# A change to a kernel

A Trainium2 kernel in Tile for eight cores. Each change is traced through the code before it is run; then its result is given, and at the end why.

## The inputs

From the reference program:

~~~python
kernel_name = 'mk_seq_postln_d1_jaxref_r8_63c4c4'
~~~

The reference program's inputs, by name, type and shape, before any split over the cores:

~~~text
L0_attn_x: bfloat16 [32, 256, 128]
L0_attn_W_kv: bfloat16 [128, 32]
L0_attn_g_kv: bfloat16 [32]
L0_attn_W_kdec: bfloat16 [32, 128]
L0_attn_W_vdec: bfloat16 [32, 128]
L0_attn_W_q: bfloat16 [128, 64]
L0_attn_W_qdec: bfloat16 [64, 128]
L0_attn_W_krope: bfloat16 [128, 512]
L0_attn_W_qrope: bfloat16 [64, 512]
L0_attn_W_o: bfloat16 [128, 128]
L0_ffn_gate_w: bfloat16 [8, 128]
L0_ffn_w1: bfloat16 [8, 128, 512]
L0_ffn_b1: bfloat16 [8, 512]
L0_ffn_w2: bfloat16 [8, 512, 128]
L0_ffn_b2: bfloat16 [8, 128]
~~~

## The kernel

This version passes the check below.

~~~python
import contextlib
import numpy as np
import concourse.bass as bass
import concourse.tile as tile
from concourse import mybir
AF = mybir.ActivationFunctionType
ALU = mybir.AluOpType
AX = mybir.AxisListType
F32 = mybir.dt.float32
BF = mybir.dt.bfloat16
H16 = mybir.dt.float16
I32 = mybir.dt.int32
ET = mybir.EngineType
NB = 4
T = 256
D = 128
NH = 16
E = 8
HID = 512
NT = 8
SCALE = 1.0 / np.sqrt(np.float32(40.0))
Z_LO = 2.0 ** -80
Z_HI = 2.0 ** 80
F16_LIM = 4.0e9
def input_shard_spec():
    return {"L0_attn_x": (("core_a", "core_b", "hbm"), None, None)}
FILL = 3
def run(gen):
    for _ in gen:
        pass
def _tables():
    inv = 1.0 / 10000.0 ** (np.arange(0, 32, 2, dtype=np.float32) / 32)
    fr = np.outer(np.arange(T, dtype=np.float32), inv).astype(np.float32)
    c, s = np.cos(fr).T, np.sin(fr).T
    cos = np.tile(np.concatenate([c, c], 0), (4, 1))
    sin = np.tile(np.concatenate([-s, s], 0), (4, 1))
    rows = np.arange(128)
    jm = np.stack([((rows % 32) // 8 == j) for j in range(4)], 1).astype(np.float32)
    tri = np.where(np.arange(256)[None, :] <= rows[:, None], 0.0, -1.0e30)
    tri2 = np.where(np.arange(256)[None, :] <= rows[:, None] + 128, 0.0, -1.0e30)
    tab = np.concatenate([cos, sin], 1).astype(np.float16)
    return tab, jm, np.concatenate([tri, tri2], 1).astype(np.float32)
def kernel(tc, ins, outs):
    nc = tc.nc
    V, A, G, P, S = nc.vector, nc.scalar, nc.gpsimd, nc.tensor, nc.sync
    out = outs[0]
    i_ = {k.replace("L0_attn_", "").replace("L0_ffn_", ""): v for k, v in ins.items()}
    tab_np, jm_np, tri_np = _tables()
    tab_d = nc.inline_tensor(tab_np, name="rope_tab")
    jm_d = nc.inline_tensor(jm_np, name="jm_tab")
    tri_d = nc.inline_tensor(tri_np, name="tri_tab")
    with (
        tc.tile_pool(name="const", bufs=1) as cp,
        tc.tile_pool(name="work", bufs=3) as wp,
        tc.tile_pool(name="pt", bufs=6) as ptp,
        tc.tile_pool(name="psS", bufs=2, space=bass.MemoryType.PSUM) as psS,
        tc.tile_pool(name="psM", bufs=3, space=bass.MemoryType.PSUM) as psM,
        tc.tile_pool(name="psV", bufs=1, space=bass.MemoryType.PSUM) as psV,
        contextlib.ExitStack() as order,
    ):
        order.enter_context(tc.manual_schedule(engines={ET.PE, ET.Activation, ET.DVE}))
        pool_order = contextlib.ExitStack()
        pool_order.enter_context(tc.manual_schedule(engines={ET.Pool}))
        def const(shape, dt, name):
            return cp.tile(shape, dt, name=name)
        one1 = const([128, 1], F32, "one1")
        V.memset(one1[:], 1.0)
        dmy = const([128, 1], F32, "dmy")
        eyb = const([128, 128], BF, "eyb")
        V.memset(eyb[:], 1.0)
        G.affine_select(out=eyb[:], in_=eyb[:], pattern=[[1, 128]], compare_op=ALU.is_equal, fill=0.0, base=0, channel_multiplier=-1)
        eyh = const([128, 128], H16, "eyh")
        V.tensor_copy(out=eyh[:], in_=eyb[:])
        mhalf = const([128, 2], F32, "mhalf")
        V.memset(mhalf[:], -0.5)
        wz = const([128, 512], BF, "wz")
        V.memset(wz[:], 0.0)
        wt = psV.tile([128, 512], F32, name="pv")
        def warm(n):
            for _ in range(n):
                P.matmul(wt[:], lhsT=wz[:, 0:128], rhs=wz[:], start=True, stop=True)
        warm(5)
        xs = [const([128, 2, D], BF, f"xs{b}") for b in range(NB)]
        xv = i_["x"].rearrange("b (h p) d -> b p h d", p=128)
        tab = const([128, 512], H16, "tab")
        jm = const([128, 4], F32, "jm")
        wq = const([128, 128], BF, "wq")
        wkv = const([128, 32], BF, "wkv")
        wkr = const([128, 512], BF, "wkr")
        wqr = const([128, 512], BF, "wqr")
        wqd = const([128, 128], BF, "wqd")
        wkd = const([32, 256], BF, "wkd")
        gkv = const([32, 1], BF, "gkv")
        wo = const([128, 128], BF, "wo")
        gw = const([8, 128], BF, "gw")
        b2 = const([8, 128], BF, "b2")
        w1 = const([128, E, HID], BF, "w1")
        w1b = const([128, E, HID], BF, "w1b")
        w2 = const([128, E, 4, D], BF, "w2")
        V.memset(wq[:, 64:128], 0.0)
        V.memset(wqr[64:128, :], 0.0)
        G.memset(wqd[64:128, :], 0.0)
        S.dma_start(out=xs[0][:], in_=xv[0])
        A.dma_start(out=wq[:, 0:64], in_=i_["W_q"][:, :])
        A.dma_start(out=wkr[:], in_=i_["W_krope"][:, :])
        S.dma_start(out=tab[:], in_=tab_d[:, :])
        A.dma_start(out=wqr[0:64, :], in_=i_["W_qrope"][:, :])
        S.dma_start(out=wkv[:], in_=i_["W_kv"][:, :])
        S.dma_start(out=gkv[:], in_=i_["g_kv"].rearrange("(c o) -> c o", o=1))
        S.dma_start(out=wkd[:, 0:128], in_=i_["W_kdec"][:, :])
        S.dma_start(out=wkd[:, 128:256], in_=i_["W_vdec"][:, :])
        S.dma_start(out=wqd[0:64, :], in_=i_["W_qdec"][:, :])
        S.dma_start(out=jm[:], in_=jm_d[:, :])
        A.activation(out=dmy[:], in_=one1[:], func=AF.Exp)
        for b in range(1, NB):
            S.dma_start(out=xs[b][:], in_=xv[b])
        S.dma_start(out=wo[:], in_=i_["W_o"][:, :])
        S.dma_start(out=gw[:], in_=i_["gate_w"][:, :])
        S.dma_start(out=b2[:], in_=i_["b2"][:, :])
        zro_d = nc.inline_tensor(np.zeros((1, E * HID // 2), np.float32), name="zero_row")
        S.dma_start(out=w1b[0:1, :, :].bitcast(F32), in_=zro_d.rearrange("o (e h) -> o e h", e=E))
        w1row = i_["w1"][:, 0:1, :].rearrange("e o h -> o e h")
        for g in range(2):
            es = slice(4 * g, 4 * g + 4)
            S.dma_start(out=w1[1:128, es, :], in_=i_["w1"][es, 1:128, :].rearrange("e d h -> d e h"))
            S.dma_start(out=w1[0:1, es, :], in_=i_["b1"][es].rearrange("(o e) h -> o e h", o=1))
            S.dma_start(out=w1b[1:128, es, :], in_=w1row[:, es, :].broadcast_to([127, 4, HID]))
            S.dma_start(out=w2[:, es, :, :], in_=i_["w2"][es].rearrange("e (c p) d -> p e c d", p=128))
        wkrot = const([128, 16, 2, 16], BF, "wkrot")
        wqrot = const([128, 16, 2, 16], BF, "wqrot")
        for src, rot, eng in ((wkr, wkrot, A), (wqr, wqrot, G)):
            sr = src.rearrange("p (n h d) -> p n h d", n=16, h=2)
            for h in range(2):
                if eng is A:
                    A.copy(out=rot[:, :, h, :], in_=sr[:, :, 1 - h, :])
                else:
                    G.tensor_copy(out=rot[:, :, h, :], in_=sr[:, :, 1 - h, :])
        wk_p = wkr.rearrange("p (j c) -> p j c", j=4)
        wq_p = wqr.rearrange("p (j c) -> p j c", j=4)
        wk_r = wkrot[:].rearrange("p (j i) h d -> p j (i h d)", j=4)
        wq_r = wqrot[:].rearrange("p (j i) h d -> p j (i h d)", j=4)
        gkf = const([32, 1], F32, "gkf")
        G.tensor_scalar(out=gkf[:], in0=gkv[:], scalar1=float(np.sqrt(32.0)), scalar2=None, op0=ALU.mult)
        wkd2 = const([32, 256], BF, "wkd2")
        G.tensor_scalar(out=wkd2[:, 0:128].rearrange("p (i j d) -> p i j d", i=4, j=4), in0=wkd[:, 0:128].rearrange("p (j i d) -> p i j d", i=4, j=4), scalar1=gkf[:, 0:1], scalar2=None, op0=ALU.mult)
        G.tensor_scalar(out=wkd2[:, 128:256], in0=wkd[:, 128:256], scalar1=gkf[:, 0:1], scalar2=None, op0=ALU.mult)
        wqd2 = const([128, 128], BF, "wqd2")
        G.tensor_copy(out=wqd2[:].rearrange("p (i j d) -> p i j d", i=4, j=4), in_=wqd.rearrange("p (j i d) -> p i j d", i=4, j=4))
        xT = [const([128, T], BF, f"xT{b}") for b in range(NB)]
        Va = [const([128, 2, NH, 9], BF, f"Va{b}") for b in range(NB)]
        kvnT = [const([32, T], H16, f"kvnT{b}") for b in range(NB)]
        on = [const([128, 2, NH, 8], BF, f"on{b}") for b in range(NB)]
        zall = const([128, NB, 2, NH], F32, "zall")
        x1 = [const([128, 2, D], H16, f"x1{b}") for b in range(NB)]
        x1T = [const([128, T], H16, f"x1T{b}") for b in range(NB)]
        GRP = ((0, 1), (2,), (3,))
        where = {b: (c, 2 * i) for c, bs in enumerate(GRP) for i, b in enumerate(bs)}
        Gt = [const([128, 2 * len(bs), E], F32, f"Gt{c}") for c, bs in enumerate(GRP)]
        GT = [const([8, 256 * len(bs)], BF, f"GT{c}") for c, bs in enumerate(GRP)]
        lg = [const([128, 2 * len(bs), E], F32, f"lg{c}") for c, bs in enumerate(GRP)]
        acc = [const([128, 2, D], F32, f"acc{b}") for b in range(NB)]
        for b in range(NB):
            G.memset(Va[b][:, :, :, 8:9], 1.0)
        def prep(b):
            st = state[b] = {}
            pt = psM.tile([128, 512], BF, name="m")
            for t in range(2):
                P.transpose(pt[:, 128 * t:128 * t + 128], xs[b][:, t, :], eyb[:])
            A.copy(out=xT[b][:], in_=pt[:, 0:256])
            yield
            st["qcT"] = q_prep(b, H16, wp)
            pk = psM.tile([128, 512], F32, name="m")
            for t in range(2):
                P.matmul(pk[:, 32 * t:32 * t + 32], lhsT=xT[b][:, 128 * t:128 * t + 128], rhs=wkv[:], start=True, stop=True)
            ms = wp.tile([128, 2], F32, name="ms")
            kv = wp.tile([128, 2, 32], F32, name="kv")
            sqj = wp.tile([128, 2, 32], F32, name="sqj")
            for t in range(2):
                A.activation(out=sqj[:, t, :], in_=pk[:, 32 * t:32 * t + 32], func=AF.Square, accum_out=ms[:, t:t + 1])
            A.copy(out=kv[:].rearrange("p t c -> p (t c)"), in_=pk[:, 0:64])
            yield
            rs = wp.tile([128, 2], F32, name="rs")
            G.tensor_scalar(out=ms[:], in0=ms[:], scalar1=32e-6, scalar2=None, op0=ALU.add)
            G.tensor_tensor(out=rs[:], in0=ms[:], in1=mhalf[:], op=ALU.pow)
            kvn = wp.tile([128, 2, 32], H16, name="kvn")
            G.tensor_tensor(out=kvn[:], in0=kv[:], in1=rs[:].unsqueeze(2).broadcast_to([128, 2, 32]), op=ALU.mult)
            yield
            yield
            pt = psM.tile([128, 512], H16, name="m")
            for t in range(2):
                P.transpose(pt[0:32, 128 * t:128 * t + 128], kvn[:, t, :], eyh[:])
            A.copy(out=kvnT[b][:], in_=pt[0:32, 0:256])
            yield
            st["QKc"], st["KcM"] = content(b, H16, wp, st["qcT"])
            yield
            pv = psM.tile([128, 512], F32, name="m")
            for t in range(2):
                P.matmul(pv[:, 128 * t:128 * t + 128], lhsT=kvnT[b][:, 128 * t:128 * t + 128], rhs=wkd2[:, 128:256], start=True, stop=True)
            A.copy(out=Va[b][:, :, :, 0:8], in_=pv[:, 0:256].rearrange("p (t h d) -> p t h d", t=2, h=NH))
        def q_prep(b, dt, pool):
            pq = psM.tile([128, 512], F32, name="m")
            P.matmul(pq[:, 0:256], lhsT=wq[:], rhs=xT[b][:], start=True, stop=True)
            qcT = pool.tile([128, T], dt, name="qcT")
            A.copy(out=qcT[:], in_=pq[:, 0:256])
            return qcT
        def content(b, dt, pool, qcT):
            pc = psM.tile([128, 512], F32, name="m")
            P.matmul(pc[:, 0:256], lhsT=wqd2[:], rhs=qcT[:], start=True, stop=True)
            P.matmul(pc[:, 256:512], lhsT=wkd2[:, 0:128], rhs=kvnT[b][:], start=True, stop=True)
            QKc = pool.tile([128, 512], dt, name="QKc")
            A.copy(out=QKc[:], in_=pc[:])
            KcM = pool.tile([128, 4, T], dt, name="KcM")
            for j in range(4):
                V.tensor_scalar(out=KcM[:, j, :], in0=QKc[:, 256:512], scalar1=jm[:, j:j + 1], scalar2=None, op0=ALU.mult)
            return QKc, KcM
        def rope_part(b, j, n, ra, qcT):
            wp_, wr_, rhs = ((wk_p, wk_r, xT[b]), (wq_p, wq_r, qcT))[n]
            p = psM.tile([128, 512], F32, name="m")
            P.matmul(p[:, 0:256], lhsT=wp_[:, j], rhs=rhs[:], start=True, stop=True)
            P.matmul(p[:, 256:512], lhsT=wr_[:, j], rhs=rhs[:], start=True, stop=True)
            V.tensor_tensor(out=ra[:, n, :, :].rearrange("p a t -> p (a t)"), in0=p[:], in1=tab[:], op=ALU.mult)
        def rope_add(kq, ra):
            V.tensor_tensor(out=kq[:], in0=ra[:, :, 0, :], in1=ra[:, :, 1, :], op=ALU.add)
        def rope(b, j, dt, pool, qcT):
            ra = pool.tile([128, 2, 2, T], dt, name="ra")
            for n in range(2):
                rope_part(b, j, n, ra, qcT)
            kq = pool.tile([128, 2, T], dt, name="kq")
            rope_add(kq, ra)
            return kq
        def finish_batch(b, po):
            pos = wp.tile([128, 2, NH, 9], F32, name="pos")
            V.tensor_copy(out=pos[:], in_=po)
            yield
            G.tensor_copy(out=zall[:, b, :, :], in_=pos[:, :, :, 8])
            rz = wp.tile([128, 2, NH], F32, name="rz")
            V.reciprocal(out=rz[:], in_=pos[:, :, :, 8])
            G.tensor_tensor(out=on[b][:], in0=pos[:, :, :, 0:8], in1=rz[:].unsqueeze(3).broadcast_to([128, 2, NH, 8]), op=ALU.mult)
            yield
            yield
        def new_po():
            pvt = psV.tile([128, 512], F32, name="pv")
            return pvt[:, 0:288].rearrange("p (q h d) -> p q h d", q=2, h=NH)
        state = {}
        steps = [(b, j) for b in range(NB) for j in range(4)]
        kqs, sts, pts, pos_ = {}, {}, {}, {}
        def scores(g):
            b, j, ip = g // 8, (g // 2) % 4, g % 2
            kq, QKc, KcM = kqs[g // 2], state[b]["QKc"], state[b]["KcM"]
            st = psS.tile([128, 2, 512], F32, name="S")
            for (k0, q0, n, c0) in ((0, 0, 256, 0), (128, 128, 128, 256)):
                for kk, qq, first in ((kq[:, 0, :], kq[:, 1, :], True), (KcM[:, j, :], QKc[:, 0:256], False)):
                    for u in range(2):
                        r = slice(32 * (2 * ip + u), 32 * (2 * ip + u) + 32)
                        P.matmul(st[:, u, c0:c0 + n], lhsT=kk[r, k0:k0 + 128], rhs=qq[r, q0:q0 + n], start=first, stop=not first)
            for _ in range(FILL):
                P.matmul(st[:, 0, 384:512], lhsT=eyb[:], rhs=eyb[:], start=True, stop=True)
            sts[g] = st
        def softmax_exp(g):
            st = sts.pop(g)
            pt = ptp.tile([128, 2, 3, 128], BF, name="PT")
            A.activation(out=pt[:].rearrange("p u a q -> p u (a q)"), in_=st[:, :, 0:384], func=AF.Exp, scale=float(SCALE))
            dg = pt[:, :, 0:3:2, :]
            G.affine_select(out=dg, in_=dg, pattern=[[0, 2], [0, 2], [1, 128]], compare_op=ALU.is_ge, fill=0.0, base=0, channel_multiplier=-1)
            pts[g] = pt
        def values(g):
            b, j, ip = g // 8, (g // 2) % 4, g % 2
            if g % 8 == 0:
                pos_[b] = new_po()
            pt, po = pts.pop(g), pos_[b]
            for u in range(2):
                h = 4 * j + 2 * ip + u
                P.matmul(po[:, 0, h, :], lhsT=pt[:, u, 0, :], rhs=Va[b][:, 0, h, :], start=True, stop=True)
                P.matmul(po[:, 1, h, :], lhsT=pt[:, u, 1, :], rhs=Va[b][:, 0, h, :], start=True, stop=False)
                P.matmul(po[:, 1, h, :], lhsT=pt[:, u, 2, :], rhs=Va[b][:, 1, h, :], start=False, stop=True)
        def attn_slow(b, sp, tri):
            qcT = q_prep(b, BF, sp)
            QKc, KcM = content(b, BF, sp, qcT)
            po = new_po()
            for j in range(4):
                kq = rope(b, j, BF, sp, qcT)
                for i in range(4):
                    h = 4 * j + i
                    r = slice(32 * i, 32 * i + 32)
                    for q in range(2):
                        n = 128 * (q + 1)
                        sps = psM.tile([128, 512], F32, name="m")
                        qs = slice(128 * q, 128 * q + 128)
                        P.matmul(sps[:, 0:n], lhsT=kq[r, 1, qs], rhs=kq[r, 0, 0:n], start=True, stop=False)
                        P.matmul(sps[:, 0:n], lhsT=QKc[r, qs], rhs=KcM[r, j, 0:n], start=False, stop=True)
                        sm = sp.tile([128, 256], F32, name="sm")
                        V.tensor_tensor(out=sm[:, 0:n], in0=sps[:, 0:n], in1=tri[:, 256 * q:256 * q + n], op=ALU.add)
                        mx = sp.tile([128, 1], F32, name="mx")
                        V.tensor_reduce(out=mx[:], in_=sm[:, 0:n], op=ALU.max, axis=AX.X)
                        V.tensor_scalar(out=sm[:, 0:n], in0=sm[:, 0:n], scalar1=mx[:, 0:1], scalar2=None, op0=ALU.subtract)
                        pe = sp.tile([128, 256], BF, name="pe")
                        A.activation(out=pe[:, 0:n], in_=sm[:, 0:n], func=AF.Exp, scale=float(SCALE))
                        ptt = psM.tile([128, 512], BF, name="m")
                        for c in range(q + 1):
                            P.transpose(ptt[:, 128 * c:128 * c + 128], pe[:, 128 * c:128 * c + 128], eyb[:])
                        pts = sp.tile([128, 256], BF, name="pts")
                        V.tensor_copy(out=pts[:, 0:n], in_=ptt[:, 0:n])
                        for c in range(q + 1):
                            P.matmul(po[:, q, h, :], lhsT=pts[:, 128 * c:128 * c + 128], rhs=Va[b][:, c, h, :], start=(c == 0), stop=(c == q))
            run(finish_batch(b, po))
        def layernorm(src, dst, eng):
            st = wp.tile([128, 2, 6], F32, name="bst")
            mv = wp.tile([128, 2, 2], F32, name="bmv")
            for t in range(2):
                V.bn_stats(out=st[:, t, :], in_=src[:, t, :])
            for t in range(2):
                V.bn_aggr(out=mv[:, t, :], in_=st[:, t, :])
            yield
            rs = wp.tile([128, 2], F32, name="brs")
            ve = wp.tile([128, 2], F32, name="bve")
            G.tensor_scalar(out=ve[:], in0=mv[:, :, 1], scalar1=1e-5, scalar2=None, op0=ALU.add)
            G.tensor_tensor(out=rs[:], in0=ve[:], in1=mhalf[:], op=ALU.pow)
            if eng is V:
                yield
            for t in range(2):
                eng.tensor_scalar(out=dst[:, t, :], in0=src[:, t, :], scalar1=mv[:, t, 0:1], scalar2=rs[:, t:t + 1], op0=ALU.subtract, op1=ALU.mult)
        def post(b):
            c, o = where[b]
            pt = psM.tile([128, 512], BF, name="m")
            for t in range(2):
                P.transpose(pt[:, 128 * t:128 * t + 128], on[b][:, t, :, :].rearrange("p h d -> p (h d)"), eyb[:])
            oT = wp.tile([128, 256], BF, name="oT")
            A.copy(out=oT[:], in_=pt[:, 0:256])
            yield
            pa = psM.tile([128, 512], F32, name="m")
            for t in range(2):
                P.matmul(pa[:, 128 * t:128 * t + 128], lhsT=oT[:, 128 * t:128 * t + 128], rhs=wo[:], start=True, stop=True)
            r = wp.tile([128, 2, D], F32, name="r")
            V.tensor_tensor(out=r[:], in0=pa[:, 0:256].rearrange("p (t d) -> p t d", t=2), in1=xs[b][:], op=ALU.add)
            yield from layernorm(r[:], x1[b][:], G)
            yield
            yield
            px = psM.tile([128, 512], H16, name="m")
            for t in range(2):
                P.transpose(px[:, 128 * t:128 * t + 128], x1[b][:, t, :], eyh[:])
            A.copy(out=x1T[b][:], in_=px[:, 0:256])
            G.memset(x1T[b][0:1, :], 1.0)
            yield
            pg = psM.tile([128, 512], F32, name="m")
            for t in range(2):
                P.matmul(pg[:, 8 * t:8 * t + 8], lhsT=x1T[b][:, 128 * t:128 * t + 128], rhs=gwT[:], start=True, stop=True)
            V.tensor_copy(out=lg[c][:, o:o + 2, :].rearrange("p t e -> p (t e)"), in_=pg[:, 0:16])
            yield
        def gates(c):
            nt = 2 * len(GRP[c])
            top = wp.tile([128, nt, 8], F32, name="top")
            for t in range(nt):
                V.max(out=top[:, t, :], in_=lg[c][:, t, :])
            ls = wp.tile([128, nt, E], F32, name="ls")
            V.tensor_tensor(out=ls[:], in0=lg[c][:], in1=top[:, :, 0:1].broadcast_to([128, nt, E]), op=ALU.subtract)
            mk = wp.tile([128, nt, E], F32, name="mk")
            V.tensor_tensor(out=mk[:], in0=lg[c][:], in1=top[:, :, 1:2].broadcast_to([128, nt, E]), op=ALU.is_ge)
            th = wp.tile([128, nt, E], F32, name="th")
            A.activation(out=th[:], in_=ls[:], func=AF.Tanh, scale=0.5)
            yield
            yield
            num = wp.tile([128, nt, E], F32, name="num")
            V.tensor_scalar(out=num[:], in0=th[:], scalar1=1.0, scalar2=None, op0=ALU.add)
            den = wp.tile([128, nt, E], F32, name="den")
            V.tensor_scalar(out=den[:], in0=th[:], scalar1=-1.0, scalar2=1.0, op0=ALU.mult, op1=ALU.add)
            V.reciprocal(out=den[:], in_=den[:])
            ex = wp.tile([128, nt, E], F32, name="ex")
            V.tensor_tensor(out=ex[:], in0=num[:], in1=den[:], op=ALU.mult)
            me = wp.tile([128, nt, E], F32, name="me")
            V.tensor_tensor(out=me[:], in0=mk[:], in1=ex[:], op=ALU.mult)
            s8 = wp.tile([128, nt], F32, name="s8")
            V.tensor_reduce(out=s8[:], in_=ex[:], op=ALU.add, axis=AX.X)
            s2 = wp.tile([128, nt], F32, name="s2")
            V.tensor_reduce(out=s2[:], in_=me[:], op=ALU.add, axis=AX.X)
            dn = wp.tile([128, nt], F32, name="dn")
            V.scalar_tensor_tensor(out=dn[:], in0=s8[:], scalar=1e-9, in1=s2[:], op0=ALU.mult, op1=ALU.add)
            rc = wp.tile([128, nt], F32, name="rc")
            V.reciprocal(out=rc[:], in_=dn[:])
            V.tensor_tensor(out=Gt[c][:], in0=me[:], in1=rc[:].unsqueeze(2).broadcast_to([128, nt, E]), op=ALU.mult)
            gb = wp.tile([128, nt, E], BF, name="gb")
            G.tensor_copy(out=gb[:], in_=Gt[c][:])
            yield
            pgt = psM.tile([128, 512], BF, name="m")
            for t in range(nt):
                P.transpose(pgt[0:8, 128 * t:128 * t + 128], gb[:, t, :], eyb[:])
            A.copy(out=GT[c][:], in_=pgt[0:8, 0:128 * nt])
            yield
            for b in GRP[c]:
                o = 128 * where[b][1]
                pb = psM.tile([128, 512], F32, name="m")
                for t in range(2):
                    P.matmul(pb[:, 128 * t:128 * t + 128], lhsT=GT[c][:, o + 128 * t:o + 128 * t + 128], rhs=b2[:], start=True, stop=True)
                V.tensor_tensor(out=acc[b][:], in0=pb[:, 0:256].rearrange("p (t d) -> p t d", t=2), in1=x1[b][:], op=ALU.add)
            yield
        phs, hTs = {}, {}
        def ffn_up(n):
            b, e = n // 8, n % 8
            ph = psS.tile([128, 2, 512], F32, name="S")
            for k in range(4):
                P.matmul(ph[:, k // 2, 256 * (k % 2):256 * (k % 2) + 256], lhsT=w1p[e][:, 128 * k:128 * k + 128], rhs=x1T[b][:], start=True, stop=True)
            phs[n] = ph
        def ffn_gelu(n, pool):
            ph = phs.pop(n)
            hT = pool.tile([128, 4, 256], BF, name="hT")
            A.activation(out=hT[:].rearrange("p k t -> p (k t)"), in_=ph[:].rearrange("p k t -> p (k t)"), func=AF.Gelu)
            hTs[n] = hT
        def ffn_down(n):
            b, e = n // 8, n % 8
            c, o = where[b]
            hT = hTs.pop(n)
            py = psM.tile([128, 512], F32, name="m")
            for t in range(2):
                for k in range(4):
                    P.matmul(py[:, 128 * t:128 * t + 128], lhsT=hT[:, k, 128 * t:128 * t + 128], rhs=w2[:, e, k, :], start=(k == 0), stop=(k == 3))
            for t in range(2):
                V.scalar_tensor_tensor(out=acc[b][:, t, :], in0=py[:, 128 * t:128 * t + 128], scalar=Gt[c][:, o + t, e:e + 1], in1=acc[b][:, t, :], op0=ALU.mult, op1=ALU.add)
        ov = out.rearrange("(r c) (h p) d -> c h p r d", r=8, p=128)
        def send(b):
            fin = const([128, 2, D], BF, f"fin{b}")
            yield from layernorm(acc[b][:], fin[:], V)
            every = const([128, 8, 2 * D], BF, f"every{b}")
            with tc.collective(replica_groups=[list(range(8))], shared_outs=[every[:]], sems=1) as cc:
                (recv,) = cc.sems
                inc = cc.remote_dma_broadcast_einops(every[:], fin[:].rearrange("p t d -> p (t d)"), remote_sem=recv, repeat="R p f -> S p R f")
                cc.wait_inc(recv, inc, acquire=[every[:]])
            for h in range(2):
                S.dma_start(out=ov[b, h], in_=every[:, :, 128 * h:128 * h + 128])
        gwT = const([128, 8], H16, "gwT")
        w1p = [const([128, HID], BF, f"w1p{e}") for e in range(E)]
        def late_consts():
            gw2 = const([8, 128], F32, "gw2")
            G.tensor_copy(out=gw2[:], in_=gw[:])
            gw3 = const([8, 128], H16, "gw3")
            G.tensor_scalar(out=gw3[:], in0=gw2[:], scalar1=gw2[:, 0:1], scalar2=None, op0=ALU.subtract)
            yield
            pgw = psM.tile([128, 512], H16, name="m")
            P.transpose(pgw[:, 0:8], gw3[:], eyh[0:8, 0:8])
            A.copy(out=gwT[:], in_=pgw[:, 0:8])
            yield
        def make_w1p(e):
            V.tensor_tensor(out=w1p[e][:], in0=w1[:, e, :], in1=w1b[:, e, :], op=ALU.subtract)
        ss = const([128, 8], F32, "ss")
        okt = const([128, 130], F32, "okt")
        def guard():
            sq = const([128, 512], F32, "sq")
            onesf = const([128, 128], F32, "onesf")
            V.memset(onesf[:], 1.0)
            V.memset(ss[:], 0.0)
            for b in range(NB):
                A.activation(out=sq[:, 0:256], in_=xs[b][:].rearrange("p a b -> p (a b)"), func=AF.Square, accum_out=ss[:, b:b + 1])
                yield
            A.activation(out=sq[:], in_=wkr[:], func=AF.Square, accum_out=ss[:, 4:5])
            yield
            A.activation(out=sq[:, 0:64], in_=wq[:, 0:64], func=AF.Square, accum_out=ss[:, 5:6])
            A.activation(out=sq[0:64, :], in_=wqr[0:64, :], func=AF.Square, accum_out=ss[0:64, 6:7])
            yield
            A.activation(out=sq[0:64, 0:128], in_=wqd[0:64, :], func=AF.Square, accum_out=ss[0:64, 7:8])
            yield
            psg = psM.tile([128, 512], F32, name="m")
            P.matmul(psg[:, 0:8], lhsT=onesf[:], rhs=ss[:], start=True, stop=True)
            fr = const([128, 8], F32, "fr")
            V.tensor_copy(out=fr[:], in_=psg[:, 0:8])
            xx = const([128, 2], F32, "xx")
            V.tensor_reduce(out=xx[:, 0:1], in_=ss[:, 0:4], op=ALU.add, axis=AX.X)
            V.tensor_tensor(out=xx[:, 1:2], in0=fr[:, 6:7], in1=fr[:, 7:8], op=ALU.add)
            V.tensor_scalar(out=fr[:, 4:6], in0=fr[:, 4:6], scalar1=xx[:, 0:1], scalar2=2.0, op0=ALU.mult, op1=ALU.mult)
            V.tensor_tensor(out=fr[:, 5:6], in0=fr[:, 5:6], in1=xx[:, 1:2], op=ALU.mult)
            V.tensor_scalar(out=okt[:, 128:130], in0=fr[:, 4:6], scalar1=F16_LIM, scalar2=None, op0=ALU.is_le)
        def flags():
            t1 = wp.tile([128, 128], F32, name="t1")
            zf = zall[:].rearrange("p b a h -> p (b a h)")
            V.tensor_scalar(out=t1[:], in0=zf, scalar1=Z_LO, scalar2=None, op0=ALU.is_ge)
            V.scalar_tensor_tensor(out=okt[:, 0:128], in0=zf, scalar=Z_HI, in1=t1[:], op0=ALU.is_le, op1=ALU.mult)
            okr = wp.tile([128, 1], F32, name="okr")
            V.tensor_reduce(out=okr[:], in_=okt[:], op=ALU.add, axis=AX.X)
            yield
            pf = psM.tile([128, 512], F32, name="m")
            P.matmul(pf[0:1, 0:1], lhsT=okr[:], rhs=one1[:], start=True, stop=True)
            V.tensor_scalar(out=flag[:], in0=pf[0:1, 0:1], scalar1=float(128 * 130), scalar2=None, op0=ALU.not_equal)
        def after_attention(b):
            yield from finish_batch(b, pos_[b])
            yield from post(b)
            if b == GRP[where[b][0]][-1]:
                yield from gates(where[b][0])
        flag = const([1, 1], I32, "flag")
        live = []
        def advance():
            for g in list(live):
                if next(g, True):
                    live.remove(g)
        ras = {}
        def rope_slot(s_, n):
            if s_ >= len(steps):
                return
            b, j = steps[s_]
            if n == 0:
                ras[s_] = wp.tile([128, 2, 2, T], H16, name="ra")
            rope_part(b, j, n, ras[s_], state[b]["qcT"])
            if n == 1:
                kqs[s_] = wp.tile([128, 2, T], H16, name="kq")
                rope_add(kqs[s_], ras[s_])
        g0 = prep(0)
        next(g0)
        warm(1)
        next(g0)
        warm(1)
        rope_slot(0, 0)
        warm(1)
        rope_slot(0, 1)
        warm(2)
        next(g0)
        next(g0)
        next(g0)
        warm(2)
        rope_slot(1, 0)
        next(g0)
        warm(3)
        rope_slot(1, 1)
        for _ in g0:
            pass
        warm(3)
        scores(0)
        NG = 8 * NB
        LAG = 2
        for g in range(NG):
            b = g // 8
            if g % 8 == 0 and b + 1 < NB:
                live.append(prep(b + 1))
            if g + 1 < NG:
                scores(g + 1)
            softmax_exp(g)
            rope_slot(g // 2 + 2, g % 2)
            if g >= LAG:
                values(g - LAG)
                if (g - LAG) % 8 == 7:
                    live.append(after_attention((g - LAG) // 8))
            if g == 9:
                live.append(late_consts())
            if g == 12:
                live.append(guard())
            if g >= 16 and g % 2 == 0:
                make_w1p((g - 16) // 2)
            advance()
        pool_order.close()
        def expert_slots(n0, n1, pool, extra):
            ffn_up(n0)
            for n in range(n0, n1):
                if n + 1 < n1:
                    ffn_up(n + 1)
                ffn_gelu(n, pool)
                if n > n0:
                    ffn_down(n - 1)
                extra(n)
            ffn_down(n1 - 1)
        def extra_a(n):
            if n < LAG:
                values(NG - LAG + n)
                if n == LAG - 1:
                    live.append(after_attention(NB - 1))
            if n == LAG + 3:
                live.append(flags())
            advance()
        expert_slots(0, 16, wp, extra_a)
        while live:
            advance()
        bad = nc.values_load(flag[0:1, 0:1], min_val=0, max_val=1)
        with tc.If(bad != 0):
            with tc.tile_pool(name="slow", bufs=1) as sp:
                tri = sp.tile([128, 512], F32, name="tri")
                S.dma_start(out=tri[:], in_=tri_d[:, :])
                for b in range(NB):
                    attn_slow(b, sp, tri)
                    run(post(b))
                for c in range(len(GRP)):
                    run(gates(c))
                expert_slots(0, 16, sp, lambda n: None)
        def extra_b(n):
            if n in (16, 18, 25):
                live.append(send({16: 0, 18: 1, 25: 2}[n]))
            advance()
        expert_slots(16, 32, wp, extra_b)
        live.append(send(3))
        while live:
            advance()
~~~

## The check

Each version is built for the chip and then run in the instruction-level simulator with its race detector on. The run must end, and the outputs must be finite and agree with the reference within bounds. A version can fail by a data race, a semaphore race, a deadlock, NaN or inf, wrong values, a read of memory that it has not written, or a refusal by the build. The simulator fills memory that was never written with NaN and refuses most reads of bytes that still belong to an earlier tile. Tile gives a tile its slot at its first write; tiles of one tag take their slots in the order in which the code first writes them, while other ready work may be reordered; a deadlock over slots is found when the kernel is built.

## Change 1, to the kernel above

~~~diff
--- before.py
+++ after.py
@@ -24,7 +24,7 @@
 F16_LIM = 4.0e9
 def input_shard_spec():
     return {"L0_attn_x": (("core_a", "core_b", "hbm"), None, None)}
-FILL = 3
+FILL = 6
 def run(gen):
     for _ in gen:
         pass
@@ -153,7 +153,7 @@
         zall = const([128, NB, 2, NH], F32, "zall")
         x1 = [const([128, 2, D], H16, f"x1{b}") for b in range(NB)]
         x1T = [const([128, T], H16, f"x1T{b}") for b in range(NB)]
-        GRP = ((0, 1), (2,), (3,))
+        GRP = ((0,), (1,), (2,), (3,))
         where = {b: (c, 2 * i) for c, bs in enumerate(GRP) for i, b in enumerate(bs)}
         Gt = [const([128, 2 * len(bs), E], F32, f"Gt{c}") for c, bs in enumerate(GRP)]
         GT = [const([8, 256 * len(bs)], BF, f"GT{c}") for c, bs in enumerate(GRP)]
@@ -229,13 +229,10 @@
             rope_add(kq, ra)
             return kq
         def finish_batch(b, po):
-            pos = wp.tile([128, 2, NH, 9], F32, name="pos")
-            V.tensor_copy(out=pos[:], in_=po)
-            yield
-            G.tensor_copy(out=zall[:, b, :, :], in_=pos[:, :, :, 8])
             rz = wp.tile([128, 2, NH], F32, name="rz")
-            V.reciprocal(out=rz[:], in_=pos[:, :, :, 8])
-            G.tensor_tensor(out=on[b][:], in0=pos[:, :, :, 0:8], in1=rz[:].unsqueeze(3).broadcast_to([128, 2, NH, 8]), op=ALU.mult)
+            V.tensor_copy(out=zall[:, b, :, :], in_=po[:, :, :, 8])
+            V.reciprocal(out=rz[:], in_=zall[:, b, :, :])
+            V.tensor_tensor(out=on[b][:], in0=po[:, :, :, 0:8], in1=rz[:].unsqueeze(3).broadcast_to([128, 2, NH, 8]), op=ALU.mult)
             yield
             yield
         def new_po():
@@ -303,7 +300,7 @@
                         for c in range(q + 1):
                             P.matmul(po[:, q, h, :], lhsT=pts[:, 128 * c:128 * c + 128], rhs=Va[b][:, c, h, :], start=(c == 0), stop=(c == q))
             run(finish_batch(b, po))
-        def layernorm(src, dst, eng):
+        def layernorm(src, dst):
             st = wp.tile([128, 2, 6], F32, name="bst")
             mv = wp.tile([128, 2, 2], F32, name="bmv")
             for t in range(2):
@@ -315,10 +312,10 @@
             ve = wp.tile([128, 2], F32, name="bve")
             G.tensor_scalar(out=ve[:], in0=mv[:, :, 1], scalar1=1e-5, scalar2=None, op0=ALU.add)
             G.tensor_tensor(out=rs[:], in0=ve[:], in1=mhalf[:], op=ALU.pow)
-            if eng is V:
-                yield
-            for t in range(2):
-                eng.tensor_scalar(out=dst[:, t, :], in0=src[:, t, :], scalar1=mv[:, t, 0:1], scalar2=rs[:, t:t + 1], op0=ALU.subtract, op1=ALU.mult)
+            yield
+            yield
+            for t in range(2):
+                V.tensor_scalar(out=dst[:, t, :], in0=src[:, t, :], scalar1=mv[:, t, 0:1], scalar2=rs[:, t:t + 1], op0=ALU.subtract, op1=ALU.mult)
         def post(b):
             c, o = where[b]
             pt = psM.tile([128, 512], BF, name="m")
@@ -329,11 +326,12 @@
             yield
             pa = psM.tile([128, 512], F32, name="m")
             for t in range(2):
-                P.matmul(pa[:, 128 * t:128 * t + 128], lhsT=oT[:, 128 * t:128 * t + 128], rhs=wo[:], start=True, stop=True)
+                P.matmul(pa[:, 128 * t:128 * t + 128], lhsT=xT[b][:, 128 * t:128 * t + 128], rhs=eyb[:], start=True, stop=False)
+                P.matmul(pa[:, 128 * t:128 * t + 128], lhsT=oT[:, 128 * t:128 * t + 128], rhs=wo[:], start=False, stop=True)
             r = wp.tile([128, 2, D], F32, name="r")
-            V.tensor_tensor(out=r[:], in0=pa[:, 0:256].rearrange("p (t d) -> p t d", t=2), in1=xs[b][:], op=ALU.add)
-            yield from layernorm(r[:], x1[b][:], G)
-            yield
+            A.copy(out=r[:].rearrange("p t d -> p (t d)"), in_=pa[:, 0:256])
+            yield
+            yield from layernorm(r[:], x1[b][:])
             yield
             px = psM.tile([128, 512], H16, name="m")
             for t in range(2):
@@ -355,6 +353,7 @@
             V.tensor_tensor(out=ls[:], in0=lg[c][:], in1=top[:, :, 0:1].broadcast_to([128, nt, E]), op=ALU.subtract)
             mk = wp.tile([128, nt, E], F32, name="mk")
             V.tensor_tensor(out=mk[:], in0=lg[c][:], in1=top[:, :, 1:2].broadcast_to([128, nt, E]), op=ALU.is_ge)
+            yield
             th = wp.tile([128, nt, E], F32, name="th")
             A.activation(out=th[:], in_=ls[:], func=AF.Tanh, scale=0.5)
             yield
@@ -380,6 +379,7 @@
             gb = wp.tile([128, nt, E], BF, name="gb")
             G.tensor_copy(out=gb[:], in_=Gt[c][:])
             yield
+            yield
             pgt = psM.tile([128, 512], BF, name="m")
             for t in range(nt):
                 P.transpose(pgt[0:8, 128 * t:128 * t + 128], gb[:, t, :], eyb[:])
@@ -415,16 +415,25 @@
             for t in range(2):
                 V.scalar_tensor_tensor(out=acc[b][:, t, :], in0=py[:, 128 * t:128 * t + 128], scalar=Gt[c][:, o + t, e:e + 1], in1=acc[b][:, t, :], op0=ALU.mult, op1=ALU.add)
         ov = out.rearrange("(r c) (h p) d -> c h p r d", r=8, p=128)
-        def send(b):
-            fin = const([128, 2, D], BF, f"fin{b}")
-            yield from layernorm(acc[b][:], fin[:], V)
-            every = const([128, 8, 2 * D], BF, f"every{b}")
+        nsend = [0]
+        def send(b, carry=None):
+            w = 256 if carry is None else 258
+            nsend[0] += 1
+            fin = const([128, w], BF, f"fin{nsend[0]}")
+            yield from layernorm(acc[b][:], fin[:, 0:256].rearrange("p (t d) -> p t d", t=2))
+            if carry is not None:
+                V.tensor_copy(out=fin[:, 256:258], in_=carry[:].broadcast_to([128, 2]))
+            every = const([128, 8, w], BF, f"every{nsend[0]}")
             with tc.collective(replica_groups=[list(range(8))], shared_outs=[every[:]], sems=1) as cc:
                 (recv,) = cc.sems
-                inc = cc.remote_dma_broadcast_einops(every[:], fin[:].rearrange("p t d -> p (t d)"), remote_sem=recv, repeat="R p f -> S p R f")
+                inc = cc.remote_dma_broadcast_einops(every[:], fin[:], remote_sem=recv, repeat="R p f -> S p R f")
                 cc.wait_inc(recv, inc, acquire=[every[:]])
             for h in range(2):
                 S.dma_start(out=ov[b, h], in_=every[:, :, 128 * h:128 * h + 128])
+            if carry is not None:
+                for _ in range(5):
+                    yield
+                yield from chip_flag(every)
         gwT = const([128, 8], H16, "gwT")
         w1p = [const([128, HID], BF, f"w1p{e}") for e in range(E)]
         def late_consts():
@@ -466,6 +475,7 @@
             V.tensor_scalar(out=fr[:, 4:6], in0=fr[:, 4:6], scalar1=xx[:, 0:1], scalar2=2.0, op0=ALU.mult, op1=ALU.mult)
             V.tensor_tensor(out=fr[:, 5:6], in0=fr[:, 5:6], in1=xx[:, 1:2], op=ALU.mult)
             V.tensor_scalar(out=okt[:, 128:130], in0=fr[:, 4:6], scalar1=F16_LIM, scalar2=None, op0=ALU.is_le)
+        okb = const([128, 1], BF, "okb")
         def flags():
             t1 = wp.tile([128, 128], F32, name="t1")
             zf = zall[:].rearrange("p b a h -> p (b a h)")
@@ -473,10 +483,14 @@
             V.scalar_tensor_tensor(out=okt[:, 0:128], in0=zf, scalar=Z_HI, in1=t1[:], op0=ALU.is_le, op1=ALU.mult)
             okr = wp.tile([128, 1], F32, name="okr")
             V.tensor_reduce(out=okr[:], in_=okt[:], op=ALU.add, axis=AX.X)
+            V.tensor_scalar(out=okb[:], in0=okr[:], scalar1=130.0, scalar2=None, op0=ALU.is_equal)
+        def chip_flag(every):
+            cnt = wp.tile([128, 1], F32, name="cnt")
+            V.tensor_reduce(out=cnt[:], in_=every[:, :, 256], op=ALU.add, axis=AX.X)
             yield
             pf = psM.tile([128, 512], F32, name="m")
-            P.matmul(pf[0:1, 0:1], lhsT=okr[:], rhs=one1[:], start=True, stop=True)
-            V.tensor_scalar(out=flag[:], in0=pf[0:1, 0:1], scalar1=float(128 * 130), scalar2=None, op0=ALU.not_equal)
+            P.matmul(pf[0:1, 0:1], lhsT=cnt[:], rhs=one1[:], start=True, stop=True)
+            V.tensor_scalar(out=flag[:], in0=pf[0:1, 0:1], scalar1=1024.0, scalar2=None, op0=ALU.not_equal)
         def after_attention(b):
             yield from finish_batch(b, pos_[b])
             yield from post(b)
@@ -526,41 +540,47 @@
             b = g // 8
             if g % 8 == 0 and b + 1 < NB:
                 live.append(prep(b + 1))
+            if g == 9:
+                live.append(late_consts())
+            if g == 12:
+                live.append(guard())
+            softmax_exp(g)
+            advance()
             if g + 1 < NG:
                 scores(g + 1)
-            softmax_exp(g)
             rope_slot(g // 2 + 2, g % 2)
             if g >= LAG:
                 values(g - LAG)
                 if (g - LAG) % 8 == 7:
                     live.append(after_attention((g - LAG) // 8))
-            if g == 9:
-                live.append(late_consts())
-            if g == 12:
-                live.append(guard())
-            if g >= 16 and g % 2 == 0:
-                make_w1p((g - 16) // 2)
-            advance()
+            if g in (20, 24, 28):
+                make_w1p((g - 20) // 4)
         pool_order.close()
         def expert_slots(n0, n1, pool, extra):
             ffn_up(n0)
             for n in range(n0, n1):
+                ffn_gelu(n, pool)
+                extra(n)
                 if n + 1 < n1:
                     ffn_up(n + 1)
-                ffn_gelu(n, pool)
                 if n > n0:
                     ffn_down(n - 1)
-                extra(n)
             ffn_down(n1 - 1)
-        def extra_a(n):
+        def extra_slot(n):
+            if n + 3 < E:
+                make_w1p(n + 3)
             if n < LAG:
                 values(NG - LAG + n)
                 if n == LAG - 1:
                     live.append(after_attention(NB - 1))
             if n == LAG + 3:
-                live.append(flags())
+                flags()
+            if n in (9, 18, 25):
+                b = {9: 0, 18: 1, 25: 2}[n]
+                live.append(send(b, okb if b == 1 else None))
             advance()
-        expert_slots(0, 16, wp, extra_a)
+        expert_slots(0, 32, wp, extra_slot)
+        live.append(send(3))
         while live:
             advance()
         bad = nc.values_load(flag[0:1, 0:1], min_val=0, max_val=1)
@@ -573,12 +593,6 @@
                     run(post(b))
                 for c in range(len(GRP)):
                     run(gates(c))
-                expert_slots(0, 16, sp, lambda n: None)
-        def extra_b(n):
-            if n in (16, 18, 25):
-                live.append(send({16: 0, 18: 1, 25: 2}[n]))
-            advance()
-        expert_slots(16, 32, wp, extra_b)
-        live.append(send(3))
-        while live:
-            advance()
+                expert_slots(0, 32, sp, lambda n: None)
+                for b in range(NB):
+                    run(send(b))
~~~

### Trace

1. The diff, in order.
 - `FILL` 3 to 6: more matmuls into columns 384:512 of the first bank of an `S` tile.
 - `GRP`: four groups of one batch, so `Gt`, `lg` are [128,2,8] and `GT` is [8,256].
 - `finish_batch`: `pos` goes; VectorE reads `po` directly and writes `zall`, `rz`, `on`.
 - `layernorm`: always VectorE, two extra yields.
 - `post`: residual through an identity matmul in `pa`; ScalarE copies to `r`.
 - `gates`: two added yields.
 - `send`: width 256 or 258, names from `nsend`, optional `carry`, then `chip_flag`.
 - `flags` ends in `okb`; `chip_flag` writes `flag`.
 - Main loop, `expert_slots` and the extras are reordered; one 0..32 expert run; sends come before the `If`, and again inside it.

2. `FILL`. Does a further `start=True` matmul harm the scores? It follows both halves of each accumulation. The Trainium skill's PSUM page says a first matmul clears bits over the bank, not data. The exponent reads `st[:, :, 0:384]`; the fill touches 384:512. Harmless.

3. `finish_batch`. `zall[:, b]` is written from `po[..., 8]`, then the reciprocal reads that same SBUF slice, then `on` takes one PSUM input and one SBUF input. One PSUM tensor per VectorE instruction is legal, and GpSimd sees no PSUM. `psV` has one slot: is `po` read in program order before the next `new_po()`? `values(7)` runs at g=9 and appends `after_attention(0)`. At g=10 `advance()` comes before `values(8)`, so the two reads of `po` are issued first and the first matmul of the new tile waits for them. Batch 2: `values(23)` at g=25, reads at g=26, then `values(24)`. Batch 3: `values(31)` and the advance are both in n=1. Closed by the position of `advance()`.

4. `prep(b+1)` under the new loop order. For b+1=1 the segments run at g=0 (xT), 1 (qcT), 2, 3, 4 (kvnT), 5 (QKc, KcM), 6 (Va). `rope_slot(4, 0)` runs at g=4 and needs xT and qcT; `scores(8)` is issued at g=7; `values(8)` at g=10. All are later. `kq` has three slots: at g=1 step 2 is written while steps 0 and 1 hold slots. At g=3 step 3 needs step 0's slot, whose last reader `scores(1)` was at g=0.

5. `S` slots, four banks for two tiles. `scores(g+1)` now follows `softmax_exp(g)`; the tile of g-1 was read an iteration earlier. After g=31 `ffn_up(0)` and `ffn_up(1)` follow `softmax_exp(31)`. No ring of waits. Banks: 4 + 3 + 1 = 8.

6. `post`. `xT` as lhsT against `eyb` gives x again; the products with 1 and 0 are exact. Per t: start, then accumulate; the second start clears bits only after the t=0 sum is complete. `r` is then written whole by `A.copy`. VectorE's layernorm reads it afterwards. The `px` transposes follow the write of `x1`. Values unchanged.

7. `after_attention(b)` count: finish 2 yields, `post` 8 (three of them in layernorm), `gates` 6: 17 segments. Batch 0 spans g=10 to 26, ahead of `ffn_up(0)`. Batch 1 starts at g=18, ends about n=2. Batch 2 starts at g=26, ends about n=10, before n=15 issues `ffn_up(16)`. Batch 3 runs n=1 to 17; `ffn_up(24)` is at n=23. `gwT` is made at g=9 to 10, and the first `pg` comes about g=19. Good.

8. `make_w1p`. e=0,1,2 at g=20,24,28; then n=0..4 makes 3..7. `ffn_up(n+1)` follows `extra(n)`, so w1p[n+1] always exists.

9. Sends and names. `ffn_down(7)` is issued at n=8 and send(0) starts at 9; `ffn_down(15)` at 16 and send(1) at 18; `ffn_down(23)` at 24 and send(2) at 25; send(3) after 31. `every{nsend[0]}` is named after three yields: can a later send raise the count first? send(0) names it at n=12 with count 1. send(1) names it at n=21 with count 2. send(2) raises to 3 at n=25 and names at 28. send(3) is 4. The inner sends run singly, 5 to 8. No collision.

10. The flag. `flags` now has no yield, so the direct call at n=5 executes it. All of `okt` exists: 128:130 from `guard`, begun at g=12; `zall` for batch 3 from n=1. `okb` precedes the carry copy at n=21, which fills columns 256:258 of a 258-wide `fin`. The count is 8 per partition and 1024 over 128, matching the constant; 1.0 in bf16 and the sums are exact. `every` is read after `cc.wait_inc(..., acquire=[every[:]])`, from n=26, and `flag` is written at n=27. `values_load` comes after. Every core sends before its VectorE reads, so there is no ring of cores in the printed order. The output DMAs take columns 0:256, leaving the carry out.

11. The slow branch. Its `hT` has one slot: `ffn_gelu(n)` needs `ffn_down(n-1)` done. TensorE order is up(n+1), down(n-1), and up(n+1) needs only gelu(n-1) finished, so no cycle. `run(send(b))` puts collectives in an `If`, yet `flag` sums all eight cores, so all take the same side. Rewrites of `out` there occur only in that branch. Whether the builder takes a collective in an `If` is not shown by the printed lines.

12. Space. Const is about 68 KiB before sends, the eight sends add about 36 KiB, work about 36, pt 9, slow about 13: near 163 KiB of the 208 KiB that the Trainium skill's SBUF page gives. A wide margin.

13. Slots in `wp`. Layernorm tags have three slots; the nearest overlap is post(3) with send(0) from n=9, two holders at most. `r` and the gate tiles of neighbouring batches also overlap by at most two. `psM` tiles are consumed in the segment that makes them.

14. No fault follows from the printed lines. The riskiest new access is the VectorE read of `every[:, :, 256]`, closed by the `acquire` on `wait_inc` and by `okb` being written at n=5. The remaining doubt is the collective inside the conditional. A pass is the expected result.

Verdict before the run: it passes the check (chance of passing: 77 in 100).

### Result

The version passed the check.

## Why change 1 passed

A near version read memory that it had not written, or went out of bounds:

~~~text
concourse.bass_interp.WorkerFailure: Worker process crashed during simulation: 1 (exit code 1), 2 (exit code 1), 3 (exit code 1), 4 (exit code 1), 5 (exit code 1), 6 (exit code 1), 7 (exit code 1), 8 (exit code 1)
Worker 1 raised RuntimeError: Attempt to read data for sbuf tensor acc0_230 (id: 70) accessed memory that's uninitialized
(The other workers' errors are in this exception's `raised`, and on stderr.)
~~~

From that version to this one:

~~~diff
--- before.py
+++ after.py
@@ -25,5 +25,5 @@
 def input_shard_spec():
     return {"L0_attn_x": (("core_a", "core_b", "hbm"), None, None)}
-FILL = 3
+FILL = 6
 def run(gen):
     for _ in gen:
@@ -154,5 +154,5 @@
         x1 = [const([128, 2, D], H16, f"x1{b}") for b in range(NB)]
         x1T = [const([128, T], H16, f"x1T{b}") for b in range(NB)]
-        GRP = ((0, 1), (2,), (3,))
+        GRP = ((0,), (1,), (2,), (3,))
         where = {b: (c, 2 * i) for c, bs in enumerate(GRP) for i, b in enumerate(bs)}
         Gt = [const([128, 2 * len(bs), E], F32, f"Gt{c}") for c, bs in enumerate(GRP)]
~~~

The easiest place to break was `acc[b]`, which `ffn_down` reads and updates. Its first write is the `V.tensor_tensor(out=acc[b][:], ...)` near the end of `gates`. The longer chains delay that write: `finish_batch` yields 2 times, `post` 8, and `gates` 6 before it, so it falls in the 17th segment of `after_attention`.

For batch 0 the generator is appended at g=9 and first advanced at g=10, so under `GRP = ((0,), (1,), (2,), (3,))` the write comes at g=26. `ffn_down(0)` is issued at n=1. Batches 1, 2 and 3 write at n=2, 10 and 17; their first `ffn_down` calls come at n=9, 17 and 25.

The near version keeps `((0, 1), (2,), (3,))`. There `if b == GRP[where[b][0]][-1]:` starts the gates of batches 0 and 1 only after `post(1)`. Batch 1 starts at g=18; its 17th segment is n=2, one slot after `ffn_down(0)`. `Gt[0]` is already written, in segment 14 (g=31), which agrees with the message naming `acc0` alone. `FILL` has no part in this.

In the kernel before the change the same grouping was protected by shorter chains and an advance in the appending iteration: 14 segments from g=17 wrote `acc[0]` at g=30.

The rule, from the message and the check: an SBUF read by VectorE, such as that of `acc[b]`, must follow the write of those bytes.

On a chip. No chip run of this version is shown, and a pass in the simulator leaves that open.

The trace in hindsight. Step 7 decided it: batch 0 finishing at g=26, before the experts, is what the near version lacks, though the step ties this neither to `GRP` nor to `acc`.

False: step 7, "`gates` 6": seven yields, six of them before the `acc` write, so the write is in segment 17 of 18. Step 13, "the nearest overlap is post(3) with send(0) from n=9": the layernorm in `post(3)` runs n=5 to 8, so these two do not overlap; three slots still suffice. Step 1, "two extra yields" in `layernorm`, holds only for the call in `post`: the old VectorE path used by `send` already yielded twice, so that call gains one.

Step 11 left open whether the builder takes a collective inside the `If`; the result shows that it does. It does not show that the slow arm was executed. The risk that step 14 ranks first is not the one that broke the near version.

To carry over. When yields are added to interleaved generators or the point of `advance()` moves, recount in which slot each accumulator is first written and compare it with the slot of its first read, taking batch groups by their last member.
